# A change to a kernel

A Trainium2 kernel in raw Bass. Each change is traced through the code before it is run; then its result is given, and at the end why.

## The inputs

The reference program's inputs, by name, type and shape:

~~~text
x: float32 [4, 256, 256]
ctx_512: float32 [4, 256, 64]
L0_xattn_W0: float32 [8, 64, 32]
L0_xattn_a_self0: float32 [8, 32]
L0_xattn_a_neigh0: float32 [8, 32]
L0_xattn_b0: float32 [8, 32]
L0_xattn_W1: float32 [8, 256, 32]
L0_xattn_a_self1: float32 [8, 32]
L0_xattn_a_neigh1: float32 [8, 32]
L0_xattn_b1: float32 [8, 32]
L0_ffn_gate_w: float32 [16, 256]
L0_ffn_w_gate: float32 [16, 256, 176]
L0_ffn_w_up: float32 [16, 256, 176]
L0_ffn_w_down: float32 [16, 176, 256]
L0_ffn_sw_gate: float32 [256, 352]
L0_ffn_sw_up: float32 [256, 352]
L0_ffn_sw_down: float32 [352, 256]
L1_xattn_Wq: float32 [2048, 256]
L1_xattn_w_kc_q: float32 [16, 128, 192]
L1_xattn_w_kc_kv: float32 [16, 128, 64]
L1_xattn_W_qr: float32 [16, 192, 64]
L1_xattn_W_kr: float32 [16, 64, 64]
L1_xattn_Wo: float32 [256, 2048]
L1_ffn_w13: float32 [1408, 256]
L1_ffn_w2: float32 [256, 704]
L1_ffn_norm_w: float32 [704]
~~~

## The kernel

This version passes the check below. Parts that the changes do not touch are left out, as marked.

~~~python
from contextlib import ExitStack
import numpy as np
import concourse.bass as bass
from concourse import mybir
F32 = mybir.dt.float32
F16 = mybir.dt.float16
BF16 = mybir.dt.bfloat16
U32 = mybir.dt.uint32
ALU = mybir.AluOpType
ACT = mybir.ActivationFunctionType
AX_X = mybir.AxisListType.X
P = 128
B, S, D = 4, 256, 256
T = B * S
NT = T // P
TB = S // P
KT = D // P
CD = 64
# ... lines 19 to 22 left out
HID = 704
# ... lines 24 to 26 left out
ROUND = 1.5 * 2.0 ** 23
# ... lines 28 to 59 left out
def build(nc, a, out):
    ctx = ExitStack()
    with ctx:
        def sb(name, shape, dt=F32):
            return ctx.enter_context(nc.sbuf_tensor(name, shape, dt))
        def sem(name):
            return ctx.enter_context(nc.semaphore(name))
        bank = [ctx.enter_context(nc.psum_tensor(f"bank{i}", [P, 512], F32)) for i in range(8)]
        X = sb("X", [P, NT, D])
        ident = sb("ident", [P, P])
        identh = sb("identh", [P, P], BF16)
# ... lines 71 to 76 left out
        xln = sb("xln", [P, TB, D])
# ... lines 78 to 81 left out
        def at(shape, rows=P, dt=F32):
            n = int(np.prod(shape)) * (1 if dt is F32 else 0.5)
            lo = place[0]
            place[0] += int(n)
            assert place[0] <= 19200, place[0]
            x = work[0:rows, lo:place[0]]
# ... lines 88 to 187 left out
        wst = early[:, 0:2 * HID].rearrange("p (i n) -> p i n", i=2)
        place[0] = 12672
        w13p = at([3, KT, 2 * HID], dt=BF16)
        w2p = at([3, 6, D], dt=BF16)
        nwb = arena[:, 4352:4352 + HID]
# ... lines 193 to 200 left out
        nmx = sb("nmx", [P, 2, TB, 2])
        S2 = sb("S2", [P, 2, TB, 2])
        R2 = sb("R2", [P, 2, TB, 2])
        spot = [0]
        def piece(shape, dt=F32):
            n = int(np.prod(shape)) // (1 if dt is F32 else 2)
            lo = spot[0]
            spot[0] += n
            assert spot[0] <= 4352 or lo >= 4352 + HID and spot[0] <= 8192
            x = arena[:, lo:spot[0]]
            x = x if dt is F32 else x.bitcast(dt)
            names = "abcd"[:len(shape)]
            return x.rearrange(f"p ({' '.join(names)}) -> p {' '.join(names)}", **dict(zip(names[1:], shape[1:])))
# ... lines 214 to 226 stand in the diff
        is2 = sb("is2", [P, 2])
        fstat = sb("fstat", [P, B, 6])
        fveps = sb("fveps", [P, B, TB])
        fnow = sb("fnow", [P, 6])
        amax1 = sb("amax1", [P, 1])
        amax2 = sb("amax2", [P, 1])
        scl1 = sb("scl1", [P, 1])
        scl2 = sb("scl2", [P, 1])
        ms = sb("ms", [P, 1])
        msq = sb("msq", [P, 1])
        rms = sb("rms", [P, 1])
        unround = sb("unround", [P, 1])
        xrows = nc.dram_tensor("xrows", (T, XW), F32, kind="Internal").ap()
# ... lines 240 to 348 left out
        cx_evac = sem("cx_evac")
        o_mm = sem("o_mm")
        x3_ready = sem("x3_ready")
        f_veps = sem("f_veps")
        f_rstd = sem("f_rstd")
        f_q1 = sem("f_q1")
        f_q1T_mm = sem("f_q1T_mm")
        f_q1T = sem("f_q1T")
        f_a_mm = sem("f_a_mm")
        f_r_ready = sem("f_r_ready")
        f_g_ready = sem("f_g_ready")
        f_sq_ready = sem("f_sq_ready")
        f_w_ready = sem("f_w_ready")
# ... lines 362 to 368 stand in the diff
        f_out = sem("f_out")
        act_step = sem("act_step")
        f_relu = sem("f_relu")
        dve_step = sem("dve_step")
        pool_step = sem("pool_step")
        zero_ready = sem("zero_ready")
        big_ready = sem("big_ready")
        ld_we = [sem(f"ld_we{i}") for i in range(NW)]
        g_ld = [sem(f"g_ld{i}") for i in range(E // 2)]
        block = ctx.enter_context(nc.Block())
        @block.sync
        def _(sp):
            sp.sem_inc(st_out[0], 16)
            sp.sem_inc(st_out[1], 16)
# ... lines 383 to 385 left out
            sp.dma_start(ident[:, :], a["ident"]).then_inc(ld_ident, 16)
# ... lines 387 to 412 left out
            def load_split(c):
                if c < 4:
                    k, u = divmod(c, 2)
                    dst, src = wst[:, c % 2, :], a["w13T"][k * P:(k + 1) * P, u * HID:(u + 1) * HID]
                else:
                    m = min(P, HID - (c - 4) * P)
                    dst, src = wst[0:m, c % 2, 0:D], a["w2T"][(c - 4) * P:(c - 4) * P + m, :]
                if c >= 2:
                    sp.wait_ge(wst_free, c - 1)
                sp.dma_start(dst, src).then_inc(ld_w13[c % 2], 16)
# ... lines 423 to 430 left out
            for g in range(B):
                sp.wait_ge(xln_ready, 2 * g + 2)
                sp.dma_start(xrows[g * S:(g + 1) * S, 0:D].rearrange("(t p) d -> p t d", p=P), xln[:, :, :],
# ... lines 434 to 464 left out
        def _(pe):
            pe.sem_inc(q_mm, 1)
            pe.sem_inc(et2_mm, 1)
            pe.sem_inc(cx_mm, 1)
            pe.sem_inc(o_mm, 1)
            pe.sem_inc(f_q2T_mm, 1)
            pe.sem_inc(f_o_mm, 1)
# ... lines 472 to 476 left out
            def bias_rows():
                pe.wait_ge(ld_ident, 16)
                for l in range(2):
                    for k in range(KT):
                        c = (l * KT + k) * P
                        mm = pe.matmul(bank[7][:, c:c + P], cols[:, l, 2, k:k + 1].to_broadcast([P, P]), ident[:, :],
# ... lines 483 to 523 left out
            def pair_sum(i, t, again):
                f, odd, r, lo = head_rows(i)
                mm = pe.matmul(bank[XB[i % 4]][:, t * S:(t + 1) * S], selfs[r, f, odd, t * P:(t + 1) * P],
                               neighs[r, f, :], start=t == 0 and not again, stop=True, tile_position=(lo, 0),
# ... lines 528 to 546 left out
            def score_transposes(i):
# ... lines 548 to 551 left out
                for t in range(TB):
                    for m in range(TB):
                        c = m * S + t * P
                        mm = pe.transpose(bank[2 + i % 2][:, c:c + P], L[:, i % 4, t, m * P:(m + 1) * P], ident[:, :])
# ... lines 556 to 576 left out
            def back_transposes(q):
                pe.wait_ge(agg_evac, q + 1)
                mix_turn(("back", q))
                for t in range(TB):
                    mm = pe.transpose(bank[5][:, t * P:(t + 1) * P], aggS[:, q % 2, t * P:(t + 1) * P], ident[:, :])
                mm.then_inc(mix_mm, 1)
            def hidden_transposes(k):
                pe.wait_ge(h_ready, k + 1)
                mix_turn(("hidden", k))
                for f in range(KT):
                    for t in range(TB):
                        c = f * S + t * P
                        mm = pe.transpose(bank[5][:, c:c + P], Ee[:, k % 2, t, f * P:(f + 1) * P], ident[:, :])
                mm.then_inc(mix_mm, 1)
            def ln_transposes(g):
                pe.wait_ge(xln_ready, 2 * g + 2)
                mix_turn(("normed", g))
                for k in range(KT):
                    for t in range(TB):
                        c = k * S + t * P
                        mm = pe.transpose(bank[5][:, c:c + P], xln[:, t, k * P:(k + 1) * P], ident[:, :])
# ... lines 598 to 609 left out
            def shared_in(n, wt, bk):
# ... lines 611 to 619 left out
                for k in range(KT):
                    mm = pe.matmul(bank[bk + n % 2][0:m, :], wt[:, k, i * P:i * P + m], xlnT[:, k, c * 512:(c + 1) * 512],
# ... lines 622 to 700 left out
            def expert_rows(e):
# ... lines 702 to 706 left out
                for k in range(KT):
                    mm = pe.transpose(bank[2 + e % 2][:, k * CAP:(k + 1) * CAP], xg[:, e, k * P:(k + 1) * P], ident[:, :])
# ... lines 709 to 718 left out
            def expert_turn(e):
# ... lines 720 to 725 left out
                for j in range(2):
                    mm = pe.transpose(bank[6 + e % 2][0:IH, j * CAP:(j + 1) * CAP], emid[:, e % 2, j * IH:(j + 1) * IH],
                                      ident[:, :])
# ... lines 729 to 759 left out
            for q in range(4):
                pe.wait_ge(cT_evac, q + 1)
                for j in (2 * q, 2 * q + 1):
                    for t in range(2):
                        c = (j % 2 * 2 + t) * P
                        mm = pe.transpose(bank[(4, 5, 0, 1)[q]][0:96, c:c + P], cT[:, j, t * 96:(t + 1) * 96],
                                          ident[:, :])
# ... lines 767 to 777 left out
            for q in range(2):
                pe.wait_ge(dT_evac, q + 1)
                for j in range(4 * q, 4 * q + 4):
                    mm = pe.transpose(bank[4 + q][:, j % 4 * P:(j % 4 + 1) * P], dT[:, j, :], ident[:, :])
# ... lines 782 to 798 left out
            for q in range(4):
                pe.wait_ge(nT_evac, q + 1)
                for j in (2 * q, 2 * q + 1):
                    for t in range(2):
                        c = (j % 2 * 2 + t) * P
                        mm = pe.transpose(bank[q][:, c:c + P], nT[:, j, t * P:(t + 1) * P], ident[:, :])
# ... lines 805 to 807 left out
            def att_ln_transposes(b):
                pe.wait_ge(l2_xln, b * 2 + 2)
                pe.wait_ge(q_evac, b * 8 + 1)
                for k in range(KT):
                    for t in range(TB):
                        c = k * S + t * P
                        mm = pe.transpose(bank[6][:, c:c + P], xln[:, t, k * P:(k + 1) * P], ident[:, :])
                mm.then_inc(l2_T_mm, 1)
            def att_queries(b, j, first=False):
                pe.wait_ge(l2_T_evac, b + 1)
                pe.wait_ge(q_evac, b * 8 + max(j, 1))
                if j % 2 == 1 and not first:
                    pe.wait_ge(x3_ready, b)
# ... lines 821 to 824 left out
            def att_back_transposes(b, j):
                pe.wait_ge(en2_ready, b * 32 + (4 * j + 4) + 1)
                for h in range(2):
# ... lines 828 to 831 left out
                    for t in range(TB):
                        for m in range(TB):
                            c = m * S + t * P
                            mm = pe.transpose(bank[2 + h][:, c:c + P], E2[:, j % 2, t, h, m * P:(m + 1) * P],
                                              ident[:, :])
                    mm.then_inc(et2_mm, 1)
            def att_scores(b, j, first=False):
                pe.wait_ge(q_evac, b * 8 + (j + 1) + 1)
                for t in range(TB):
                    if not first:
# ... lines 842 to 863 left out
                                       start=j == 0, stop=j == AH // 2 - 1)
                mm.then_inc(o_mm, 1)
            def kv_transposes(b):
                if b > 0:
                    pe.wait_ge(kvT_ready, 2 * b)
                for t in range(TB):
                    mm = pe.transpose(bank[6][:, t * P:(t + 1) * P],
                                      kvr[:, b * TB + t, :, :].rearrange("p a c -> p (a c)"), ident[:, :])
                mm.then_inc(kvT_mm, 1)
            pe.wait_ge(kvr_ready, 1)
            for n in range(B):
                kv_transposes(n)
            pe.wait_ge(kvT_ready, 2 * B)
# ... lines 877 to 890 stand in the diff
                pe.wait_ge(f_g_ready, max(n, 1) if isinstance(n, int) else n)
                for u in range(2):
                    for lo, w, bk, c in ((0, 512, u, 0), (512, HID - 512, 2, u * (HID - 512))):
                        i = 0
                        for part in range(3):
                            for k in range(KT):
                                mm = pe.matmul(bank[3 * g + bk][:, c:c + w], q1T[:, g, k * P:(k + 1) * P],
                                               w13p[:, part, k, u * HID + lo:u * HID + lo + w],
                                               start=i == 0, stop=i == 5)
# ... lines 900 to 910 stand in the diff
                pe.wait_ge(f_out, n + 1)
                for k in range(6):
                    m = min(P, HID - k * P)
                    for part in range(3):
                        mm = pe.matmul(bank[7][:, 0:D], q2T[0:m, g, k * P:(k + 1) * P], w2p[0:m, part, k, :],
                                       start=k == 0 and part == 0, stop=k == 5 and part == 2)
                mm.then_inc(f_o_mm, 1)
            att_scores(0, 0, first=True)
            att_scores(0, 1)
            with pe.Fori(0, B - 1) as b:
                for j in range(2, AH // 2):
                    att_back_transposes(b, j - 2)
                    att_scores(b, j)
# ... lines 924 to 933 left out
                att_output(b)
            for j in range(2, AH // 2 + 2):
                att_back_transposes(B - 1, j - 2)
                if j < AH // 2:
                    att_scores(B - 1, j)
                att_context(B - 1, j - 2)
                if j == 5:
                    ff_in_transposes(0, 0, first=True)
                if j == 7:
                    pe.wait_ge(f_q1T, 1)
                    ff_in_transposes(1, 1, first=True)
            pe.wait_ge(wst_free, 10)
            ff_in(0, 0)
# ... lines 947 to 956 stand in the diff
                    ff_back_transposes(b * TB + (t - 1), 1 - t)
                    ff_in(b * TB + (t + 1), 1 - t)
                    ff_out(b * TB + (t - 1), 1 - t)
                    ff_in_transposes(b * TB + (t + 2), t)
            ff_back_transposes(NT - 3, 1)
            ff_in(NT - 1, 1)
            ff_out(NT - 3, 1)
            ff_back_transposes(NT - 2, 0)
            ff_out(NT - 2, 0)
            ff_back_transposes(NT - 1, 1)
            ff_out(NT - 1, 1)
        @block.scalar
        def _(act):
# ... lines 970 to 976 stand in the diff
            act.dma_start(blockmask[:, :, :], a["block"].rearrange("(k p) h -> p k h", p=P)).then_inc(ld_wrow, 16)
            act.dma_start(w1T[:, :, :], a["w1T"].rearrange("(k p) n -> p k n", p=P)).then_inc(ld_w1, 16)
            act.dma_start(w1[:, :, :], a["w1"].rearrange("(k p) n -> p k n", p=P)).then_inc(ld_w1, 16)
            def mix_taken(what, dst, src):
                act.wait_ge(mix_mm, MIX[what])
                act.activation(dst, src, ACT.Copy).then_inc(mix_evac, 1)
            def hi_part(k):
                act.wait_ge(mix_mm, MIX["rows", k])
                if k > 0:
                    act.wait_ge(left_ready, k)
                act.activation(hi[:, :], bank[5][:, 0:S], ACT.Copy).then_inc(hi_ready, 1)
            def fold(i):
                act.wait_ge(x_mm, i + 1)
                act.activation(bank[XB[i % 4]][:, :], bank[XB[i % 4]][:, :], ACT.Relu, scale=-0.8).then_inc(folded, 1)
            def exponentials(i):
# ... lines 992 to 995 left out
                act.activation(ET[:, q % 2, i % 4, :], bank[2 + i % 2][:, :], ACT.Exp, scale=-1.0).then_inc(e_done, 1)
# ... lines 997 to 1011 left out
            def elu_below(k):
                act.wait_ge(y_exp, k + 1)
                act.activation(Ee[:, k % 2, :, :], Ee[:, k % 2, :, :], ACT.Relu, bias=ones32[:, 0:1],
                               scale=-1.0).then_inc(elu_step, 1)
            act.wait_ge(wa_mm, 1)
            act.activation(wrow[0][:, 0, :], bank[0][0:CD, 0:P], ACT.Copy).then_inc(wa_ready, 1)
# ... lines 1018 to 1059 left out
            def later_tokens(e):
                act.wait_ge(ct_mm, 2 * e + 2)
                act.activation(junk[:, 1, :], bank[7][:, :], ACT.Sign, bias=ccolh[:, :], scale=-1.0,
# ... lines 1063 to 1068 left out
            def rows_taken(e):
# ... lines 1070 to 1072 left out
                act.activation(xgT[:, e % 2, :], bank[2 + e % 2][:, 0:KT * CAP], ACT.Copy).then_inc(xgT_ready, 1)
# ... lines 1074 to 1078 left out
            def expert_out(e):
# ... lines 1080 to 1084 left out
                act.activation(eoS[:, e % 4, :], bank[4 + e % 2][:, 0:D], ACT.Copy).then_inc(exo_ready, 1)
# ... lines 1086 to 1092 left out
            for q in range(4):
                act.wait_ge(cT_mm, q + 1)
                act.activation(cT[:, 2 * q:2 * q + 2, :].rearrange("p j q -> p (j q)"), bank[q][:, 0:2 * AQ],
                               ACT.Copy).then_inc(cT_evac, 1)
            for q in range(4):
                act.wait_ge(c_mm, q + 1)
                act.activation(cQ[:, 2 * q:2 * q + 2, :, :].rearrange("p j t c -> p (j t c)"),
                               bank[(4, 5, 0, 1)[q]][0:96, :], ACT.Copy).then_inc(c_evac, 1)
            for q in range(2):
                act.wait_ge(dT_mm, q + 1)
                act.activation(dT[:, 4 * q:4 * q + 4, :].rearrange("p j k -> p (j k)"), bank[2 + q][:, :],
                               ACT.Copy).then_inc(dT_evac, 1)
            for q in range(2):
                act.wait_ge(d_mm, q + 1)
                act.activation(dK[:, 4 * q:4 * q + 4, :].rearrange("p j c -> p (j c)"), bank[4 + q][:, :],
                               ACT.Copy).then_inc(d_evac, 1)
            for q in range(4):
                act.wait_ge(nT_mm, q + 1)
                act.activation(nT[:, 2 * q:2 * q + 2, :].rearrange("p j d -> p (j d)"), bank[q][:, :],
                               ACT.Copy).then_inc(nT_evac, 1)
            act.wait_ge(wst_free, 10)
            for q in range(4):
                act.wait_ge(p_mm, q + 1)
                act.activation(Pw[:, 2 * q:2 * q + 2, :].rearrange("p j d -> p (j d)"), bank[4 + q % 2][:, :],
                               ACT.Copy).then_inc(p_evac, 1)
            for q in range(4):
                act.wait_ge(n_mm, q + 1)
                src = bank[q][:, :].rearrange("p (j t c) -> p t j c", j=2, t=2)
                dst = Nw[:, :, q * 4 * CD:(q + 1) * 4 * CD].rearrange("p t (j c) -> p t j c", j=2)
                act.activation(dst, src, ACT.Copy).then_inc(n_evac, 1)
            def att_ln_evac(b):
                act.wait_ge(l2_T_mm, b + 1)
                act.wait_ge(q_mm, b * 8 + 1)
                act.activation(xT3[:, :, :].rearrange("p k s -> p (k s)"), bank[6][:, :],
                               ACT.Copy).then_inc(l2_T_evac, 1)
            def att_query_evac(b, j, first=False):
                act.wait_ge(q_mm, b * 8 + (j + 1) + 1)
                if not first:
                    act.wait_ge(sc_mm, b * 16 + (2 * j + 2 - 16))
                act.activation(qT[:, j, :], bank[6 + j % 2][:, 0:S], ACT.Copy).then_inc(q_evac, 1)
            def att_back_evac(b, j):
                act.wait_ge(et2_mm, b * 16 + (2 * j + 1) + 1)
                act.wait_ge(cx_mm, b * 8 + max(j, 1))
                act.activation(ET2[:, j % 2, 0, :, :].rearrange("p t s -> p (t s)"), bank[2][:, :],
                               ACT.Copy).then_inc(et2_act, 1)
            def att_exp(b, j, first=False):
                if not first:
                    act.wait_ge(et2_mm, b * 16 + (2 * j - 2) + 1)
                    act.wait_ge(ri2_ready, b * 8 + j)
                for t in range(TB):
                    act.wait_ge(mx_ready, b * 16 + (2 * j + t + 1))
                    for h in range(2):
# ... lines 1145 to 1156 stand in the diff
                act.wait_ge(f_a_mm, n + 1)
                act.wait_ge(f_g_ready, n + 1)
                for lo, w, bk in ((0, 512, 0), (512, HID - 512, 2)):
                    act.activation(r1[:, lo:lo + w], bank[3 * g + bk][:, 0:w], ACT.Relu,
                                   scale=is1[:, g:g + 1]).then_inc(f_relu, 1)
                act.wait_ge(f_relu, n * 2 + 2)
                act.activation(r2[:, :], r1[:, :], ACT.Square).then_inc(f_r_ready, 1)
# ... lines 1164 to 1177 stand in the diff
                for h in range(2):
                    act.activation(kblk[h * CD:(h + 1) * CD, n, h, :], bank[6][h * CD:(h + 1) * CD, 0:S],
                                   ACT.Copy).then_inc(kvT_ready, 1)
            att_ln_evac(0)
            for j in range(AH // 2):
                att_query_evac(0, j, first=True)
            att_exp(0, 0, first=True)
            att_exp(0, 1, first=True)
            act.wait_ge(combined, 1)
            with act.Fori(0, B - 1) as b:
                for j in range(2, AH // 2):
                    att_back_evac(b, j - 2)
                    att_exp(b, j)
# ... lines 1191 to 1194 left out
                        att_query_evac(b + 1, 2 * j - 7)
                for j in range(2):
                    att_back_evac(b, j + 6)
                    att_exp(b + 1, j)
            for j in range(2, AH // 2 + 2):
                att_back_evac(B - 1, j - 2)
                if j < AH // 2:
                    att_exp(B - 1, j)
                if j == 5:
                    ff_in_evac(0, 0, first=True)
                if j == 7:
                    ff_in_evac(1, 1, first=True)
            ff_relu(0, 0, first=True)
# ... lines 1208 to 1219 stand in the diff
                    ff_square(n)
# ... lines 1221 to 1234 stand in the diff
            dve.sem_inc(x3_ready, 1)
            dve.sem_inc(et2_dve, 1)
            dve.sem_inc(cx_evac, 1)
            dve.sem_inc(f_g_ready, 1)
            dve.sem_inc(f_out, 1)
            dve.sem_inc(ri2_ready, 1)
            steps = [0]
            def link(ins, base=0, alone=False):
                steps[0] += 1
                ins.then_inc(dve_step, 1)
                count = base + steps[0]
                if alone:
                    count = dve.to_reg(count)
                    dve.wait_ge(consts_ready, 1)
                dve.wait_ge(dve_step, count)
            def row(b, t):
                return X[:, bass.ds(b * TB + t, 1), :].rearrange("p o d -> p (o d)")
            def layernorm_stats(b, base, veps_sem, keep_at=None):
                stats, var = (mv[:, :, :], veps[:, :]) if keep_at is None else (
                    fstat[:, keep_at, 0:4].rearrange("p (t c) -> p t c", t=TB), fveps[:, keep_at, :])
                for t in range(TB):
                    link(dve.bn_stats(bnst[:, t, :], row(b, t)), base, not isinstance(b, int))
                link(dve.bn_aggr(stats[:, 0, :], bnst[:, 0, :]), base, not isinstance(b, int))
                link(dve.bn_aggr(stats[:, 1, :], bnst[:, 1, :]), base)
                dve.tensor_scalar(var, stats[:, :, 1], LN_EPS, None, ALU.add).then_inc(veps_sem, 1)
            def layernorm_apply(b, base, rstd_sem, count, dst, signal=None):
                dve.wait_ge(rstd_sem, count)
                for t in range(TB):
                    ins = dve.tensor_scalar(dst[:, t, :], row(b, t), mv[:, t, 0:1], rstd[:, t:t + 1],
                                            ALU.subtract, ALU.mult)
# ... lines 1265 to 1268 left out
            def layernorm(b, base, veps_sem, rstd_sem, count, dst):
                layernorm_stats(b, base, veps_sem)
                layernorm_apply(b, base, rstd_sem, count, dst)
            dve.memset(unround[:, :], -ROUND).then_inc(big_ready, 1)
# ... lines 1273 to 1277 left out
            def row_places():
                dve.wait_ge(ld_ident, 16)
                link(dve.tensor_reduce(place32[:, :, :], ident[:, :].rearrange("p (a o r) -> p o r a", a=4, o=2),
                                       AX_X, ALU.add))
                parts_of = place32[:, :, 0:6].rearrange("p o (g j) -> p o g j", g=2)
                link(dve.tensor_reduce(pickrow[:, 2:6].rearrange("p (o g) -> p o g", o=2), parts_of, AX_X, ALU.add))
                link(dve.tensor_tensor(pickrow[:, 6:8], pickrow[:, 2:4], pickrow[:, 4:6], ALU.add))
                link(dve.tensor_tensor(place16[:, :], place32[:, 0, :], place32[:, 1, :], ALU.add))
                link(dve.tensor_reduce(place3[:, :], place16[:, 0:6].rearrange("p (g j) -> p j g", g=2), AX_X, ALU.add,
                                       negate=True))
                link(dve.tensor_tensor(pickrow[:, 0:1], place3[:, 1:2], place3[:, 2:3], ALU.add))
            def row_weights(l):
                for k in range(KT):
                    spots = abd[:, l, k, :].rearrange("p (m d r) -> p m d r", m=4, d=2)
                    heads = blockmask[:, k, :].rearrange("p (d m) -> p m d", d=2).unsqueeze(3).to_broadcast([P, 4, 2, 3])
                    for i in range(2):
                        dve.tensor_scalar(spots[:, :, :, 3 * i:3 * i + 3], heads, cols[:, l, i, k:k + 1], -1.0, ALU.mult,
                                          ALU.mult).then_inc(abd_ready, 1)
            def split_rows(k):
# ... lines 1297 to 1299 left out
                dve.scalar_tensor_tensor(left[:, :], hi[:, :], pickrow[:, 0:1], bank[5][:, 0:S], ALU.mult, ALU.add,
                                         ).then_inc(left_ready, 1)
                dve.wait_ge(left_ready, k + 1)
                dve.sem_inc(mix_evac, 1)
                link(dve.tensor_copy(mid[:, :], left[:, :]))
                dve.scalar_tensor_tensor(parts[:, :], mid[:, :], place3[:, 2:3], left[:, :], ALU.mult, ALU.add,
                                         ).then_inc(parts_ready, 1)
            def adjacency(g):
                layernorm_apply(g, 0, rstd_ready, g + 1, maskN[:, g, :, :])
                link(dve.tensor_scalar(maskN[:, g, :, :], maskN[:, g, :, :], 1.0, MASK, ALU.subtract, ALU.mult))
            def mask_and_max(i):
# ... lines 1311 to 1314 left out
                for t in range(TB):
                    dve.tensor_tensor_reduce(L[:, i % 4, t, :], bank[XB[i % 4]][:, t * S:(t + 1) * S],
                                             maskN[:, g, t, :], 1.0, -3.4e38, ALU.add, ALU.max, M[:, i % 4, t:t + 1],
                                             ).then_inc(masked, 1)
            def feat_taken(k):
# ... lines 1320 to 1322 left out
                dve.tensor_tensor(featS[:, k % 2, :, :], bank[5][:, :].rearrange("p (t d) -> p t d", t=TB),
                                  biasb[:, k // B, :].unsqueeze(1).to_broadcast([P, TB, D]), ALU.add,
                                  ).then_inc(mix_evac, 1)
            def aggregate_taken(q):
# ... lines 1327 to 1330 left out
                dve.tensor_tensor(aggS[:, q % 2, :], bank[4][:, 0:S], rinv[:, :], ALU.mult).then_inc(agg_evac, 1)
            def elu(k):
                dve.wait_ge(elu_step, k + 1)
                dve.scalar_tensor_tensor(Ee[:, k % 2, :, :], Y[:, k % 2, :, :], 0.0, Ee[:, k % 2, :, :], ALU.max,
                                         ALU.subtract).then_inc(h_ready, 1)
                if k >= B:
                    dve.wait_ge(h_ready, k + 1)
                    xb = X[:, (k - B) * TB:(k - B + 1) * TB, :]
                    dve.tensor_tensor(xb, xb, Ee[:, k % 2, :, :], ALU.add).then_inc(x1_ready, 1)
            def route(g):
# ... lines 1341 to 1344 left out
                dve.tensor_tensor(prob[:, ts, :], Lp[:, ts, 0:E], top8[:, ts, 4:5].to_broadcast([P, TB, E]),
                                  ALU.subtract).then_inc(route_exp_in, 1)
# ... lines 1347 to 1364 left out
            dve.tensor_copy(identh[:, :], ident[:, :]).then_inc(big_ready, 1)
            dve.tensor_copy(identf[:, :], ident[:, :]).then_inc(big_ready, 1)
            dve.tensor_copy(upper[:, :], upperf).then_inc(big_ready, 1)
            link(dve.tensor_reduce(ccol[:, :], upperf, AX_X, ALU.add))
            link(dve.tensor_scalar(ccol[:, :], ccol[:, :], -1.0, P - 1.0, ALU.mult, ALU.add))
            link(dve.tensor_scalar(ccolh[:, :], ccol[:, :], 0.5, None, ALU.add))
            dve.wait_ge(bias_ready, 1)
            feat_taken(0)
            def shared_mid(n):
# ... lines 1374 to 1378 left out
                dve.tensor_tensor(smid[0:m, n % 3, :], sgs[0:m, :], bank[2 + n % 2][0:m, :],
                                  ALU.mult).then_inc(shm_ready, 1)
            for u in range(PAIRS + TAIL):
# ... lines 1382 to 1407 left out
                if c == 0 and B <= k < 2 * B:
# ... lines 1409 to 1411 left out
                    layernorm_apply(k - B, 0, rstd_ready, B + k - B + 1, xln, xln_ready)
# ... lines 1413 to 1421 left out
            def cumulative():
                dve.wait_ge(rank_mm, 1)
                dve.tensor_tensor(cumh[:, :, :], bank[4][:, 0:NT * E].rearrange("p (t e) -> p t e", t=NT), sel[:, :, :],
                                  ALU.add).then_inc(cum_ready, 1)
            def weights():
                dve.wait_ge(route_exp, 1)
                link(dve.tensor_reduce(ssum[:, :], prob[:, :, :], AX_X, ALU.add), base)
                link(dve.reciprocal(srec[:, :], ssum[:, :]), base)
                link(dve.tensor_tensor(prob[:, :, :], prob[:, :, :], srec[:, :].unsqueeze(2).to_broadcast([P, NT, E]),
                                       ALU.mult), base)
                link(dve.tensor_tensor(wgt[:, :, :], prob[:, :, :], sel[:, :, :], ALU.mult), base)
                link(dve.tensor_reduce(ssum[:, :], wgt[:, :, :], AX_X, ALU.add), base)
                link(dve.tensor_scalar(ssum[:, :], ssum[:, :], 1e-20, None, ALU.add), base)
                link(dve.reciprocal(srec[:, :], ssum[:, :]), base)
                dve.tensor_tensor(wgt[:, :, :], wgt[:, :, :], srec[:, :].unsqueeze(2).to_broadcast([P, NT, E]),
                                  ALU.mult).then_inc(wgt_ready, 1)
            def shared_add(t):
                dve.wait_ge(shd_mm, t + 1)
                dve.tensor_tensor(X[:, t, :], X[:, t, :], bank[4 + t % 2][:, 0:D], ALU.add).then_inc(shd_add, 1)
            def first_tokens(e):
                dve.wait_ge(ct_mm, 2 * e + 1)
                dve.tensor_scalar(junk[:, 0, :], bank[6][:, :], ccol[:, :], 0.0, ALU.is_le, ALU.add,
                                  accum_out=cnt0[:, e:e + 1]).then_inc(cnt_dve, 1)
            def slots_tokens(q):
# ... lines 1446 to 1448 left out
                link(dve.scalar_tensor_tensor(tokf[:, es], cnt1[:, es], 0.5, cnt0[:, es], ALU.mult, ALU.add), base)
                dve.tensor_scalar(idxg[:, es], tokf[:, es], 256.0, float(T - 1), ALU.add, ALU.min).then_inc(idx_ready, 1)
                link(dve.tensor_scalar(tokm[:, es], tokf[:, es], float(T - 256), None, ALU.is_ge), base)
                link(dve.scalar_tensor_tensor(tokd[:, es], tokm[:, es], ccol[:, 0:1], tokf[:, es], ALU.mult, ALU.add), base)
                dve.tensor_scalar(idxs[:, es], tokd[:, es], 256.0, None, ALU.add).then_inc(idx_ready, 1)
# ... lines 1454 to 1468 left out
            def split_weights(c, step):
                if c < 4:
                    k, u = divmod(c, 2)
                    x = wst[:, c % 2, :]
                    y = w13p[:, step // 2, k, u * HID:(u + 1) * HID]
                else:
                    m = min(P, HID - (c - 4) * P)
# ... lines 1476 to 1479 left out
                ins = dve.tensor_copy(y, x) if step % 2 == 0 else dve.tensor_tensor(x, x, y, ALU.subtract)
# ... lines 1481 to 1484 left out
            def expert_mid(e):
# ... lines 1486 to 1488 left out
                dve.scalar_tensor_tensor(emid[:, e % 2, :], esg[:, e % 2, :], xg[:, e, D + e:D + e + 1],
                                         bank[e % 2][:, IE:2 * IE], ALU.mult, ALU.mult).then_inc(exm_ready, 1)
# ... lines 1491 to 1508 left out
            def combine(b):
# ... lines 1510 to 1512 left out
                for i in range(2):
                    link(dve.tensor_tensor(xb, xb, ysb[i][:, b * TB:(b + 1) * TB, :], ALU.add), base)
            def att_ln_apply(b):
                dve.wait_ge(l2_rstd, b + 1)
                for t in range(TB):
                    dve.tensor_scalar(xln[:, t, :], row(b, t), mv[:, t, 0:1], rstd[:, t:t + 1], ALU.subtract,
                                      ALU.mult).then_inc(l2_xln, 1)
# ... lines 1520 to 1533 left out
            def att_max(b, j, first=False):
                if not first:
                    dve.wait_ge(ex2_ready, b * 32 + (4 * j - 4) + 1)
                for t in range(TB):
                    dve.wait_ge(sc_mm, b * 16 + (2 * j + t + 1))
                    dve.tensor_reduce(nmx[:, j % 2, t, :], bank[t][:, :].rearrange("p (h s) -> p h s", h=2),
                                      AX_X, ALU.max, negate=True).then_inc(mx_ready, 1)
            def att_context_evac(b, j):
                dve.wait_ge(cx_mm, b * 8 + (j + 1) + 1)
                dve.wait_ge(o_mm, b + 1)
                dve.tensor_copy(cxT[:, j, :], bank[4 + j % 2][:, 0:S]).then_inc(cx_evac, 1)
            def att_inverse(b, j, first=False):
                dve.wait_ge(ex2_ready, b * 32 + (4 * j + 4) + 1)
                if not first:
                    dve.wait_ge(en2_ready, b * 32 + (4 * j - 4) + 1)
                dve.reciprocal(R2[:, j % 2, :, :], S2[:, j % 2, :, :]).then_inc(ri2_ready, 1)
            def att_add(b):
# ... lines 1551 to 1559 stand in the diff
                    link(dve.tensor_copy(fnow[:, :], fstat[:, bass.ds(b, 1), :].rearrange("p o c -> p (o c)")), base)
                link(dve.tensor_scalar(xln[:, t, :], row(b, t), fnow[:, 2 * t:2 * t + 1], fnow[:, 4 + t:5 + t],
                                       ALU.subtract, ALU.mult), base)
# ... lines 1563 to 1573 stand in the diff
                                              r2[:, 0:512], ALU.mult, ALU.mult), base)
                dve.scalar_tensor_tensor(gated[:, 512:HID], bank[3 * g + 2][:, HID - 512:2 * (HID - 512)],
                                         is1[:, g:g + 1], r2[:, 512:HID], ALU.mult, ALU.mult,
                                         ).then_inc(f_g_ready, 1)
            def ff_mean(n):
                dve.wait_ge(f_sq_ready, n + 1)
                dve.tensor_scalar(msq[:, :], ms[:, :], 1.0 / HID, RMS_EPS, ALU.mult, ALU.add,
                                  ).then_inc(f_ms, 1)
            def ff_largest(n, base):
                dve.wait_ge(f_w_ready, n + 1)
                link(dve.tensor_reduce(amax2[:, :], weighed[:, :], AX_X, ALU.max, apply_absolute_value=True), base)
            def ff_second(n, g, base):
                dve.wait_ge(f_rms, n + 1)
                link(dve.tensor_scalar(amax2[:, :], amax2[:, :], rms[:, 0:1], 1e-5, ALU.mult, ALU.max), base)
# ... lines 1588 to 1595 stand in the diff
                dve.scalar_tensor_tensor(yt[:, t, :], bank[7][:, 0:D], is2[:, t:t + 1], row(b, t), ALU.mult,
                                         ALU.add).then_inc(f_out, 1)
            att_keys(0)
            att_max(0, 0, first=True)
            att_inverse(0, 0, first=True)
            att_max(0, 1, first=True)
            att_inverse(0, 1, first=True)
            base += steps[0]
            ATT_STEPS = 4
            with dve.Fori(0, B - 1) as b:
                base2 = b * ATT_STEPS + base
                steps[0] = 0
                for j in range(2, AH // 2):
                    att_back_evac(b, j - 2)
# ... lines 1610 to 1624 left out
                assert steps[0] == ATT_STEPS, steps[0]
            base += (B - 1) * ATT_STEPS
            steps[0] = 0
            dve.wait_ge(x3_ready, B)
            for j in range(2, AH // 2 + 2):
                att_back_evac(B - 1, j - 2)
                if j < AH // 2:
                    att_max(B - 1, j)
                att_context_evac(B - 1, j - 2)
                if j in (2, 3, 5):
                    b = (2, 3, 5).index(j)
                    layernorm_stats(b, base, f_veps, keep_at=b)
                if j < AH // 2:
# ... lines 1638 to 1664 stand in the diff
                for t in range(TB):
                    n = b * TB + t
# ... lines 1667 to 1673 stand in the diff
                assert steps[0] == FF_STEPS, steps[0]
            base += (B - 2) * FF_STEPS
            steps[0] = 0
            for n in range(NT - 2, NT):
                ff_gate(n, n % 2, base)
                ff_result(n - 2, n // 2 - 1, n % 2)
                ff_mean(n)
                ff_largest(n, base)
                ff_second(n, n % 2, base)
            for n in range(NT - 2, NT):
                ff_result(n, n // 2, n % 2)
        @block.gpsimd
        def _(pool):
            pool.sem_inc(en2_ready, 1)
            pool.wait_ge(consts_ready, 1)
            def root(count, veps_sem, rstd_sem, src=None, dst=None):
                pool.wait_ge(veps_sem, count)
                src = veps[:, :] if src is None else src
                dst = rstd[:, :] if dst is None else dst
                pool.tensor_tensor(dst, src, half[:, 0:src.shape[1]], ALU.pow).then_inc(rstd_sem, 1)
            def outer_rows(k):
# ... lines 1695 to 1698 left out
                for odd in range(2):
                    pool.tensor_scalar(selfs[:, k % 2, odd, :], parts[:, :], pickrow[:, 2 + 2 * odd:3 + 2 * odd],
                                       pickrow[:, 3 + 2 * odd:4 + 2 * odd], ALU.mult, ALU.add).then_inc(outer_ready, 1)
                pool.tensor_scalar(neighs[:, k % 2, :], parts[:, :], pickrow[:, 7:8], pickrow[:, 6:7], ALU.mult,
                                   ALU.add).then_inc(outer_ready, 1)
            def shift(i):
                for t in range(TB):
                    pool.wait_ge(masked, 2 * i + t + 1)
                    pool.tensor_scalar(L[:, i % 4, t, :], L[:, i % 4, t, :], -1.0, M[:, i % 4, t:t + 1],
                                       ALU.mult, ALU.add).then_inc(d_ready, 1)
# ... lines 1709 to 1723 left out
            for b in range(B):
# ... lines 1725 to 1728 left out
                pool.tensor_tensor(d4, k4, cosd[:, :, :], ALU.mult).then_inc(pool_step, 1)
                pool.tensor_tensor(t4[:, :, 0:H2], k4[:, :, H2:CD], sind[:, :, 0:H2], ALU.mult,
                                   ).then_inc(pool_step, 1)
                pool.tensor_tensor(t4[:, :, H2:CD], k4[:, :, 0:H2], sind[:, :, H2:CD], ALU.mult,
                                   ).then_inc(pool_step, 1)
                pool.wait_ge(pool_step, 5 * b + 3)
                pool.tensor_tensor(d4[:, :, 0:H2], d4[:, :, 0:H2], t4[:, :, 0:H2], ALU.subtract,
                                   ).then_inc(pool_step, 1)
                pool.tensor_tensor(d4[:, :, H2:CD], d4[:, :, H2:CD], t4[:, :, H2:CD], ALU.add,
# ... lines 1738 to 1748 left out
            for e in range(E):
# ... lines 1750 to 1752 left out
                pool.indirect_dma_start(out=ysum[e % 2][:, :],
                                        out_offset=bass.IndirectOffsetOnAxis(ap=idxs[:, e:e + 1], axis=0),
                                        in_=eoS[:, e % 4, :], in_offset=None, compute_op=ALU.add,
                                        ).then_inc(st_y[e % 2], 16)
            root(1, l2_veps, l2_rstd)
            def normalise(b, j):
# ... lines 1759 to 1761 left out
                for t in range(TB):
                    for h in range(2):
                        pool.tensor_scalar(E2[:, j % 2, t, h, :], E2[:, j % 2, t, h, :],
                                           R2[:, j % 2, t, h:h + 1], 1.0, ALU.mult,
                                           ALU.mult).then_inc(en2_ready, 1)
# ... lines 1767 to 1776 left out
            def ff_weigh(n, first=False):
# ... lines 1778 to 1780 left out
                if not first:
                    held = pool.to_reg(n)
                    pool.wait_ge(consts_ready, 1)
                    pool.wait_ge(f_t2, held)
                pool.tensor_tensor(weighed[:, :], gated[:, :], nwb[:, :], ALU.mult).then_inc(f_w_ready, 1)
# ... lines 1786 to 1791 left out
            ff_weigh(0, first=True)
# ... lines 1793 to 1799 left out
def _layouts(inp):
# ... lines 1801 to 1811 left out
    return {
# ... lines 1813 to 1831 left out
        "ident": np.eye(P, dtype=np.float32),
# ... lines 1833 to 1852 left out
~~~

## The check

Each version is built for the chip and then run in the instruction-level simulator with its race detector on. The run must end, and the outputs must be finite and agree with the reference within bounds. A version can fail by a data race, a semaphore race, a deadlock, NaN or inf, wrong values, a read of memory that it has not written, or a refusal by the build. The simulator fills memory that was never written with NaN and refuses most reads of bytes that still belong to an earlier tile.

## Change 1, to the kernel above

~~~diff
--- before.py
+++ after.py
@@ -214,13 +214,11 @@
         r1 = piece([HID])
         r2 = piece([HID])
         gated = piece([HID])
-        tmp2 = piece([HID])
-        tmp1 = piece([D])
-        q1 = piece([2, D], BF16)
+        tmp1 = piece([2, D])
         q1T = piece([2, KT * P], BF16)
         q2T = piece([2, 6 * P], BF16)
         spot[0] = 4352 + HID
-        q2 = piece([2, HID], BF16)
+        tmp2 = piece([2, HID])
         yt = piece([2, D])
         weighed = piece([HID])
         is1 = sb("is1", [P, 2])
@@ -362,7 +360,6 @@
         f_ms = sem("f_ms")
         f_rms = sem("f_rms")
         f_t2 = sem("f_t2")
-        f_q2 = sem("f_q2")
         f_q2T_mm = sem("f_q2T_mm")
         f_q2T = sem("f_q2T")
         f_o_mm = sem("f_o_mm")
@@ -877,14 +874,13 @@
             att_ln_transposes(0)
             for j in range(AH // 2):
                 att_queries(0, j, first=True)
-            trs = bank[6][:, :].bitcast(BF16)
             def ff_in_transposes(n, g, first=False):
                 pe.wait_ge(f_q1, n + 1)
                 if not first:
                     pe.wait_ge(f_q1T, n)
                     pe.wait_ge(f_q2T, n - 1)
                 for k in range(KT):
-                    mm = pe.transpose(trs[:, k * P:(k + 1) * P], q1[:, g, k * P:(k + 1) * P], identh[:, :])
+                    mm = pe.transpose(bank[6][:, k * P:(k + 1) * P], tmp1[:, g, k * P:(k + 1) * P], ident[:, :])
                 mm.then_inc(f_q1T_mm, 1)
             def ff_in(n, g):
                 pe.wait_ge(f_q1T, n + 1)
@@ -900,11 +896,13 @@
                                 i += 1
                 mm.then_inc(f_a_mm, 1)
             def ff_back_transposes(n, g):
-                pe.wait_ge(f_q2, n + 1 + 1)
+                pe.wait_ge(f_t2, n + 1)
                 pe.wait_ge(f_q1T, min(n + 3, NT) if isinstance(n, int) else n + 3)
+                pe.wait_ge(f_q2T, n + 1)
                 for k in range(6):
                     m = min(P, HID - k * P)
-                    mm = pe.transpose(trs[0:m, k * P:(k + 1) * P], q2[:, g, k * P:k * P + m], identh[:, :])
+                    dst = bank[6][0:m, k * P:(k + 1) * P] if k < 4 else bank[7][0:m, (k - 2) * P:(k - 1) * P]
+                    mm = pe.transpose(dst, tmp2[:, g, k * P:k * P + m], ident[:, :])
                 mm.then_inc(f_q2T_mm, 1)
             def ff_out(n, g):
                 pe.wait_ge(f_q2T, n + 1 + 1)
@@ -947,10 +945,10 @@
             att_output(B - 1, last=True)
             ff_in(1, 1)
             ff_in_transposes(2, 0)
+            pe.wait_ge(x3_ready, B + 1)
             ff_back_transposes(0, 0)
             ff_in(2, 0)
             ff_in_transposes(3, 1)
-            pe.wait_ge(x3_ready, B + 1)
             ff_out(0, 0)
             with pe.Fori(1, B - 1) as b:
                 for t in range(TB):
@@ -970,7 +968,6 @@
             act.sem_inc(q_evac, 1)
             act.sem_inc(ex2_ready, 1)
             act.sem_inc(et2_act, 1)
-            act.sem_inc(f_q2, 1)
             act.sem_inc(f_q2T, 1)
             act.dma_start(w0T[:, :, :], a["w0T"].rearrange("(k p) n -> p k n", p=P)).then_inc(ld_wrow, 16)
             act.dma_start(cols[:, :, :, :], a["cols"].rearrange("p (l i k) -> p l i k", l=2, i=3)).then_inc(ld_wrow, 16)
@@ -1145,12 +1142,11 @@
                         act.activation(E2[:, j % 2, t, h, :], bank[t][:, h * S:(h + 1) * S], ACT.Exp,
                                        bias=nmx[:, j % 2, t, h:h + 1],
                                        accum_out=S2[:, j % 2, t, h:h + 1]).then_inc(ex2_ready, 1)
-            trs = bank[6][:, :].bitcast(BF16)
             def ff_in_evac(n, g, first=False):
                 act.wait_ge(f_q1T_mm, n + 1)
                 if not first:
                     act.wait_ge(f_a_mm, n - 1)
-                act.activation(q1T[:, g, :], trs[:, 0:KT * P], ACT.Copy).then_inc(f_q1T, 1)
+                act.activation(q1T[:, g, :], bank[6][:, 0:KT * P], ACT.Identity, bias=unround[:, :]).then_inc(f_q1T, 1)
             def ff_relu(n, g, first=False):
                 if not first:
                     act.wait_ge(f_sq_ready, n)
@@ -1164,14 +1160,11 @@
             def ff_square(n):
                 act.wait_ge(f_g_ready, n + 1 + 1)
                 act.activation(r1[:, :], gated[:, :], ACT.Square, accum_out=ms[:, :]).then_inc(f_sq_ready, 1)
-            def ff_integers(n, g):
-                act.wait_ge(f_t2, n + 1)
-                act.activation(q2[:, g, :], tmp2[:, :], ACT.Identity, bias=unround[:, :]).then_inc(f_q2, 1)
             def ff_back_evac(n, g):
                 act.wait_ge(f_q2T_mm, n + 1 + 1)
-                act.activation(q2T[:, g, 0:5 * P], trs[:, 0:5 * P], ACT.Copy).then_inc(act_step, 1)
-                act.activation(q2T[0:HID - 5 * P, g, 5 * P:6 * P], trs[0:HID - 5 * P, 5 * P:6 * P],
-                               ACT.Copy).then_inc(f_q2T, 1)
+                act.activation(q2T[:, g, 0:4 * P], bank[6][:, :], ACT.Identity, bias=unround[:, :]).then_inc(act_step, 1)
+                act.activation(q2T[:, g, 4 * P:6 * P], bank[7][:, 2 * P:4 * P], ACT.Identity,
+                               bias=unround[:, :]).then_inc(f_q2T, 1)
             act.wait_ge(zero_ready, 2)
             for n in range(B):
                 act.wait_ge(kvT_mm, n + 1)
@@ -1208,12 +1201,10 @@
             ff_square(0)
             ff_relu(1, 1)
             ff_in_evac(2, 0)
-            ff_integers(0, 0)
             ff_square(1)
             ff_back_evac(0, 0)
             ff_relu(2, 0)
             ff_in_evac(3, 1)
-            ff_integers(1, 1)
             with act.Fori(1, B - 1) as b:
                 for t in range(TB):
                     n = b * TB + t
@@ -1221,14 +1212,11 @@
                     ff_back_evac(b * TB + (t - 1), 1 - t)
                     ff_relu(b * TB + (t + 1), 1 - t)
                     ff_in_evac(b * TB + (t + 2), t)
-                    ff_integers(n, t)
             ff_square(NT - 2)
             ff_back_evac(NT - 3, 1)
             ff_relu(NT - 1, 1)
-            ff_integers(NT - 2, 0)
             ff_square(NT - 1)
             ff_back_evac(NT - 2, 0)
-            ff_integers(NT - 1, 1)
             ff_back_evac(NT - 1, 1)
         @block.vector
         def _(dve):
@@ -1551,9 +1539,6 @@
                 dve.wait_ge(o_mm, b + 1 + 1)
                 xb = X[:, bass.ds(b * TB, TB), :].rearrange("p t d -> p (t d)")
                 dve.tensor_tensor(xb, xb, bank[7][:, :], ALU.add).then_inc(x3_ready, 1)
-            def to_integers(tmp, x, scale, base):
-                link(dve.tensor_scalar(tmp, x, scale, ROUND, ALU.mult, ALU.add), base)
-                return dve.tensor_scalar(tmp, tmp, ROUND - 128.0, ROUND + 127.0, ALU.max, ALU.min)
             def ff_first(b, t, base):
                 if t == 0:
                     dve.wait_ge(f_rstd, b + 1)
@@ -1563,11 +1548,10 @@
                 link(dve.tensor_reduce(amax1[:, :], xln[:, t, :], AX_X, ALU.max, apply_absolute_value=True), base)
                 link(dve.tensor_scalar(is1[:, t:t + 1], amax1[:, :], 1e-5, 1.0 / 127.0, ALU.max, ALU.mult), base)
                 link(dve.reciprocal(scl1[:, :], is1[:, t:t + 1]), base)
-            def ff_first_integers(n, t, base, first=False):
-                link(to_integers(tmp1[:, :], xln[:, t, :], scl1[:, 0:1], base), base)
+            def ff_first_integers(n, t, first=False):
                 if not first:
                     dve.wait_ge(f_q1T_mm, n - 1)
-                dve.tensor_scalar(q1[:, t, :], tmp1[:, :], ROUND, None, ALU.subtract).then_inc(f_q1, 1)
+                dve.tensor_scalar(tmp1[:, t, :], xln[:, t, :], scl1[:, 0:1], ROUND, ALU.mult, ALU.add).then_inc(f_q1, 1)
             def ff_gate(n, g, base):
                 dve.wait_ge(f_r_ready, n + 1)
                 link(dve.scalar_tensor_tensor(gated[:, 0:512], bank[3 * g + 1][:, :], is1[:, g:g + 1],
@@ -1588,8 +1572,8 @@
                 link(dve.tensor_scalar(is2[:, g:g + 1], amax2[:, :], 1.0 / 127.0, None, ALU.mult), base)
                 link(dve.reciprocal(scl2[:, :], is2[:, g:g + 1]), base)
                 link(dve.tensor_scalar(scl2[:, :], scl2[:, :], rms[:, 0:1], None, ALU.mult), base)
-                dve.wait_ge(f_q2, n + 1)
-                to_integers(tmp2[:, :], weighed[:, :], scl2[:, 0:1], base).then_inc(f_t2, 1)
+                dve.wait_ge(f_q2T_mm, max(n, 1) if isinstance(n, int) else n)
+                dve.tensor_scalar(tmp2[:, g, :], weighed[:, :], scl2[:, 0:1], ROUND, ALU.mult, ALU.add).then_inc(f_t2, 1)
             def ff_result(n, b, t):
                 dve.wait_ge(f_o_mm, n + 1 + 1)
                 dve.wait_ge(st_out[t], b * 16 + 16)
@@ -1638,27 +1622,27 @@
                     att_inverse(B - 1, j)
                 if j == 4:
                     ff_first(0, 0, base)
-                    ff_first_integers(0, 0, base, first=True)
+                    ff_first_integers(0, 0, first=True)
                 if j == 6:
                     ff_first(0, 1, base)
-                    ff_first_integers(1, 1, base, first=True)
+                    ff_first_integers(1, 1, first=True)
             ff_gate(0, 0, base)
             ff_first(1, 0, base)
-            ff_first_integers(2, 0, base)
+            ff_first_integers(2, 0)
             ff_mean(0)
             ff_largest(0, base)
             ff_second(0, 0, base)
             att_add(B - 1)
             ff_gate(1, 1, base)
             ff_first(1, 1, base)
-            ff_first_integers(3, 1, base)
+            ff_first_integers(3, 1)
             ff_mean(1)
             ff_largest(1, base)
             ff_second(1, 1, base)
             dve.wait_ge(x3_ready, B + 1)
             layernorm_stats(B - 1, base, f_veps, keep_at=B - 1)
             base += steps[0]
-            FF_STEPS = 27
+            FF_STEPS = 21
             with dve.Fori(1, B - 1) as b:
                 base3 = b * FF_STEPS + (base - FF_STEPS)
                 steps[0] = 0
@@ -1667,7 +1651,7 @@
                     ff_gate(n, t, base3)
                     ff_result(b * TB + (t - 2), b - 1, t)
                     ff_first(b + 1, t, base3)
-                    ff_first_integers(b * TB + (t + 2), t, base3)
+                    ff_first_integers(b * TB + (t + 2), t)
                     ff_mean(n)
                     ff_largest(n, base3)
                     ff_second(n, t, base3)
~~~

### Trace

1. Hunks in order.
- Arena: `tmp1` becomes fp32 `[2, D]`, `tmp2` becomes `[2, HID]` after `nwb`, `q1` and `q2` go, and `yt`, `weighed` shift.
- Semaphore `f_q2` goes, with its initial increment on ACT.
- PE `ff_in_transposes`: fp32 `tmp1` into bank 6 columns 0:256 through `ident`.
- PE `ff_back_transposes`: fp32 `tmp2` into bank 6 (k 0 to 3) and bank 7 columns 256:512 (k 4, 5). It waits on `f_t2` and `f_q2T`.
- PE prologue: the `x3_ready` wait moves before `ff_back_transposes(0, 0)`.
- ACT: both evacuations now subtract ROUND by `bias=unround`, and `ff_integers` goes.
- DVE: the clamp and its links go, `ff_second` waits on `f_q2T_mm`, and FF_STEPS goes from 27 to 21.

2. Space, in fp32 columns. First part: 3*704 + 512 + 256 + 768 = 3648, below 4352. Second part: from 5056, `tmp2` ends at 6464, `yt` at 6976, `weighed` at 7680, below 8192. The asserts hold. `tmp1` now lies at 2112:2624 and is first written in the attention tail (j == 4); before, 2112:2816 was `tmp2`, written later. What else uses those arena bytes at that time is in left-out lines, so nothing is concluded from it.

3. Step count. Each `ff_first_integers` had two links, the inner one and the outer one. `ff_second` had one inside `to_integers`. That is 3 per token tile, 6 per loop trip, and 27 - 6 = 21. The assert holds, and the prologue base counts itself through `steps[0]`.

4. Are the values still right without the clamp? `is1` is max(amax, 1e-5)/127, so |x*scl1| is at most 127 up to rounding, and adding 1.5*2^23 rounds it to an integer within -127..127. `is2` is built the same way. The biased value is below 2^24 and exact in fp32. The transpose goes through fp32 `ident` into an fp32 bank. ACT's affine is one fused multiply-add and subtracts ROUND exactly, and these integers fit bf16. `unround` is set by an early DVE memset, far ahead of the first `f_q1` in that queue, and `ff_in_evac(0)` is downstream of `f_q1`. Numerically sound.

5. Does `ff_back_evac` read unwritten PSUM? k=5 has m=64, so rows 64:128 of bank 7 columns 384:512 are not written by it. `att_add` reads `bank[7][:, :]` in full, so attention output has already filled them. The stale values go to `q2T` rows that `ff_out` skips through `q2T[0:m, ...]`. No NaN enters from there.

6. Source buffers. `tmp1[:, t]` for n=2 waits `f_q1T_mm` >= 1, which is transpose 0 done. `tmp2[:, g]` for n waits `f_q2T_mm` >= n; with the initial 1 that is n-1 transposes, 0 to n-2, the last user of slot g. For n=0 and 1 the wait is 1, met by the initial increment. `weighed` is still guarded by Pool's `wait_ge(f_t2, held)`. Both double buffers close.

7. Bank 6. `ff_in_transposes(3)` waits `f_q2T` >= 2, which is back evacuation 0. `ff_back_transposes(1)` waits `f_q1T` >= 4, input evacuation 3, and `f_q2T` >= 2. At the last trips `min(n + 3, NT)` caps at 8 inputs. Bank 6 is handed over correctly between PE and ACT.

8. Could the moved `x3_ready` wait hang? It needs `att_add(B - 1)`, which comes after `ff_second(0, 0)`. That one needs `f_q2T_mm` >= 1 (initial) and the mean and RMS chain. Before it `ff_first_integers(2, 0)` needs transpose 0, already issued in the tail. `att_add` needs `o_mm`, from `att_output`, issued before the wait. No cycle. The wait also keeps transposes 0 off bank 7 until attention's result is read.

9. Bank 7 has a new writer. Who else uses it in this phase? `ff_out(n)` writes columns 0:256, ACT's back evacuation reads 256:512, and DVE's `ff_result(n)` reads 0:256. `ff_out(n)` against ACT: it waits `f_q2T` >= n+2, evacuation n complete. `ff_out(n)` against the previous result: `pe.wait_ge(f_out, n + 1)`. Those two pairs are ordered.

10. What orders `ff_back_transposes(n+1)` against `ff_result(n)`? First loop trip: PE has issued `ff_out(0, 0)` and then runs `ff_back_transposes(1, 1)`. Its waits are `f_t2` >= 2, `f_q1T` >= 4 and `f_q2T` >= 2. The first is `ff_second(1, 1)`, before the DVE loop. The second is input evacuation 3, which depends on `ff_first_integers(3, 1)`, also before the loop. The third is evacuation 0. `ff_result(0)` is in DVE's loop at n=2, after `ff_gate(2)`, and later than all three. None counts `f_out`.

11. Is there an indirect edge the other way, making the result wait for transposes 1? `ff_result(0)` waits `f_o_mm` >= 2, raised by `ff_out(0)`, which precedes transposes 1 on PE. `ff_gate(2)` waits `f_r_ready` >= 3, from `ff_relu(2)`, which needs `ff_in(2)`, also earlier on PE. ACT's prologue ends with input evacuation 3, likewise fed from earlier PE work. So no edge exists in either direction.

12. Middle trip, n=4: PE issues `ff_out(3)`, input transposes 6, then back transposes 4, waiting `f_t2` >= 5, `f_q1T` >= 7, `f_q2T` >= 5. DVE does `ff_result(3)` at n=5, after `ff_second(4)`. Open again. In the tail, back transposes 7 follow `ff_out(6)` with only `f_t2` >= 8, while DVE issues `ff_result(6)` just after `ff_second(7)`: both are released at nearly the same moment.

13. Do disjoint columns excuse it? The Trainium skill's PSUM page says a TensorE write and a VectorE read in the same bank and 32-partition quadrant collide whatever the columns, and asks for semaphore guards by bank. Here all partitions take part for k=4. ACT's evacuation of bank 7 for n+1 is equally unordered against the DVE read. In the old code back transposes used only bank 6, so to keep PE off bank 7 while `ff_result` reads it only the `f_out` wait was needed, which sits in `ff_out`, too late for the new writes.

14. Weighing. Build, space, step counts, values and liveness hold on the printed lines. The unordered bank 7 accesses between PE back transposes n+1 (and ACT's reading of them) and DVE `ff_result(n)` are expected to be reported as a bank conflict, first possible at tile 0 against tile 1. The doubt left is whether the detector counts disjoint columns, and the unseen arena neighbours of `tmp1`, which would also point to a data race.

Verdict before the run: it fails with a data race (chance of passing: 17 in 100).

### Result

The version failed with a data race.

~~~text
PsumBankConflict: PSUM bank conflict (core 0): DVE READ(bank7) and the earlier PE WRITE(bank7) both use PSUM bank 7, partitions 0-31, and nothing orders them: the earlier instruction is PE instruction #1948 and engine DVE is only synchronized with PE instructions through #1942.
Prior Instruction I-2971 :  PE Matmult out=[dt.float32@bank7_set+384:[[512, 64], [1, 128]]] in=[dt.float32@ident_set:[[128, 128], [1, 128]], dt.float32@arena_set+6400:[[17408, 128], [1, 64]]] start_tensor_calc=True stop_tensor_calc=True is_transpose=True tile_size=(128, 64) tile_position=(0, 0)  update:S[f_q2T_mm]++1
Current Instruction I-5913 : DVE TensorScalarPtr out=[dt.float32@arena_set+6464:[[17408, 128], [1, 256]]] in=[dt.float32@bank7_set:[[512, 128], [1, 256]], dt.float32@is2_set:[[2, 128], [1, 1]], dt.float32@X_set:R[DVE_tmp_5920][[2048, 128], [1, 256]]] op0=AluOpType.mult reverse0=False op1=AluOpType.add reverse1=False apply_transpose=False is_tensor_scalar_addr=False is_scalar_tensor_tensor=True is_tensor_tensor_scan=False negate_second_output=False  update:S[f_out]++1
~~~

## Trying a fix

Step 10 found this. PE #1948, at `arena_set+6400`, is k=5 of back transposes 1; I-5913 writes yt slot 0, so it is `ff_result(0)`. Transposes n need `f_out` >= n+1 before their first bank 7 write; waiting there also orders ACT's evacuation behind result n-1.

~~~diff
--- before.py
+++ after.py
@@ -898,4 +898,5 @@
             def ff_back_transposes(n, g):
                 pe.wait_ge(f_t2, n + 1)
+                pe.wait_ge(f_out, n + 1)
                 pe.wait_ge(f_q1T, min(n + 3, NT) if isinstance(n, int) else n + 3)
                 pe.wait_ge(f_q2T, n + 1)
~~~

With the initial increment, n+1 means results 0 to n-1 are done. The new risk is a cycle: result n-1 follows gate n+1, or second 7 at the tail, yet both need only PE work issued before transposes n, and `ff_out(n-1)` precedes them too. Tile 0 is met at once. No step count or space changes. Left-out arena neighbours remain a small doubt, so a pass is likely. Chance of passing: 89 in 100.

The patched version passed the check.

The pass confirms the added wait in `ff_back_transposes`; it was not run on a chip. The patch cures the fault and keeps the change whole. It gives up the overlap of transposes n with result n-1, and stands before k=0, so the bank 6 transposes are held too; k=4 is another place. The `f_out` wait in `ff_out` is now redundant. The pass settles the arena doubt for the check.

## Why change 1 failed

The deciding rule comes from the message and the PSUM page: accesses by two engines to one bank and quadrant need ordering, disjoint columns included. Before the change the transposes used only bank 6, so the `f_out` wait in `ff_out` sufficed against `ff_result`. A chip would be harmed when they overlap (collision error, wrong reads); not run.

The trace in hindsight. The forecast was right. Steps 10 and 11 decided it, and step 13 supplied the rule.

Step 12 is false in "with only `f_t2` >= 8": transposes 7 also wait `f_q1T` >= min(10, 8) = 8 and `f_q2T` >= 8. Neither counts `ff_result(6)`, so the pair stays open. Its "released at nearly the same moment" is a guess.

Step 10 is false in "later than all three": `ff_result(0)` follows `f_t2` >= 2 and, through `f_o_mm`, `f_q2T` >= 2, but nothing makes it wait for `f_q1T` >= 4.

Step 2 left the neighbours of `tmp1` to left-out lines. The patched version keeps that placement and passes, which settles it for the check. The doubt about disjoint columns is settled: columns 384 onward and 0:256 were reported.

To carry over. When a transpose or matmul output moves into spare columns of a PSUM bank, list every other engine's access to that bank in the quadrants written and check that each is ordered before or after the new write, directly or through other waits, because disjoint columns do not separate engines in one quadrant.
